# A change to a kernel

A Trainium2 kernel in Tile for eight cores. Each change is traced through the code before it is run; then its result is given, and at the end why.

## The inputs

From the reference program:

~~~python
kernel_name = 'mk_seq_preln_d1_jaxref_r4_cb5bee'
~~~

The reference program's inputs, by name, type and shape, before any split over the cores:

~~~text
L0_attn_x: bfloat16 [16, 1024, 256]
L0_attn_W_ret: bfloat16 [256, 256]
L0_attn_b_ret: bfloat16 [256]
L0_attn_ln1_scale: bfloat16 [256]
L0_attn_ln1_bias: bfloat16 [256]
L0_attn_W1: bfloat16 [256, 1024]
L0_attn_b1: bfloat16 [1024]
L0_attn_W2: bfloat16 [1024, 256]
L0_attn_b2: bfloat16 [256]
L0_attn_ln2_scale: bfloat16 [256]
L0_attn_ln2_bias: bfloat16 [256]
L0_ffn_W_fc: bfloat16 [1024, 256]
L0_ffn_ln_w: bfloat16 [1024]
L0_ffn_ln_b: bfloat16 [1024]
L0_ffn_W_proj: bfloat16 [256, 1024]
~~~

## The kernel

This version passes the check below. Parts that the changes do not touch are left out, as marked.

~~~python
from contextlib import ExitStack
from concourse import bass, mybir
from concourse.libnrt import PhysicalAddress, get_dma_mask_from_physical, logical_to_physical_core_id
BF = mybir.dt.bfloat16
F32 = mybir.dt.float32
ACT = mybir.ActivationFunctionType
ALU = mybir.AluOpType
MESH = ("core_a", "core_b", "hbm")
# ... lines 9 to 16 stand in the diff
    return {"L0_attn_x": (MESH, None, None)}
def phys_core(arm, rank):
    lg = arm.logical - arm.logical % 8 + rank
    return logical_to_physical_core_id(lg, arm.node_id_4, trn_type="TRN2")
def route(arm):
    rank = arm.logical % 8
    dst = phys_core(arm, 0)
    mask = get_dma_mask_from_physical(phys_core(arm, rank), dst)
    return rank, PhysicalAddress.from_phys(dst), mask
class Buf:
    def __init__(self, pool, name):
        self.pool, self.name, self.h, self.ops = pool, name, None, []
# ... lines 29 to 35 stand in the diff
        self.ops = []
        self.last = {}
        self.pools = {}
    def pool(self, name, n):
# ... lines 40 to 46 stand in the diff
        o.scratch = any(b.name in SCRATCH for b in [*reads, *writes] for b in [b if isinstance(b, Buf) else b[0]])
        norm = lambda accs: [(a, None) if isinstance(a, Buf) else a for a in accs]
        for b, part in norm(reads):
            for (bb, pp), st in self.last.items():
                if bb is b and (part is None or pp is None or part == pp):
                    o.preds.update(st[0])
        for b, part in norm(writes):
            for (bb, pp), st in self.last.items():
                if bb is b and (part is None or pp is None or part == pp):
                    o.preds.update(st[0])
                    o.preds.update(st[1])
        for b, part in norm(reads):
            self.last.setdefault((b, part), [set(), set()])[1].add(o)
            o.bufs.add(b)
# ... lines 61 to 66 stand in the diff
        for b in o.bufs:
            b.ops.append(o)
        self.ops.append(o)
        return o
    def lat(self, a, b):
        return self.SAME[a] if a == b else 180
    def schedule(self):
        for o in reversed(self.ops):
# ... lines 75 to 139 stand in the diff
def build(pr, K):
    pools = {"u": 2, "uT": 2, "tT": 3, "wT": 4, "zT": 2, "zn": 2, "hT": 3, "aT": 3, "p2": 2, "o": 2, "v": 2, "vT": 4,
             "st": 8, "mv": 8, "ve": 8, "rs": 8, "sm": 8, **BANKS}
    for n, c in pools.items():
        pr.pool(n, c)
    B = lambda pool, name: pr.buf(pool, name)
    V = lambda eng: {"DVE": K.nc.vector, "ACT": K.nc.scalar, "POOL": K.nc.gpsimd}[eng]
    MM = 0.513
# ... lines 148 to 154 stand in the diff
    load("ldwret", w["wret"], None, 131072, lambda: K.load_w("wret"))
    load("ldx1", xg[1], 0, 262144, lambda: K.load_x(1, 0))
    load("ldw1", w["w1"], None, 524288, lambda: K.load_w("w1"))
    load("ldg2", w["g2"], None, 65536, lambda: K.load_bc("g2"))
    load("ldbl2", w["bl2"], None, 65536, lambda: K.load_bc("bl2"))
    load("ldwfc", w["wnat"], 0, 524288, lambda: K.load_w("wfc"))
    load("ldwp", w["wnat"], 1, 524288, lambda: K.load_w("wp"))
    load("ldw2", w["w2"], None, 524288, lambda: K.load_w("w2"))
    load("ldx2", xg[2], 0, 262144, lambda: K.load_x(2, 0))
    for u in range(len(UNITS[3])):
        load(f"ldx3_{u}", xg[3], u, 262144 * UNITS[3][u] / 4, lambda u=u: K.load_x(3, u))
    vt = B("tr", "vt")
# ... lines 167 to 201 stand in the diff
            nm = f"A{g}_{ui}"
            js = list(range(nj))
# ... lines 204 to 223 stand in the diff
                ups[:, 0:256 * nj].rearrange("p (k j q) -> p k j q", k=2, j=nj)), reads=[ups], writes=[uT], lag=lag)
            zT, wT = B("zT", "zT" + nm), B("wT", "wT" + nm)
            for n in range(2):
                rp, tT = B("mm", f"rp{nm}_{n}"), B("tT", f"tT{nm}_{n}")
                def mm(e, rp=rp, uT=uT, n=n, N=N):
                    for k in range(2):
                        K.nc.tensor.matmul(rp[:, 0:N], K.wret[:, k, n * P:(n + 1) * P], uT[:, k, 0:N],
                                           start=(k == 0), stop=(k == 1))
                pr.op(f"rp{nm}_{n}", {"PE": 2 * N * MM}, mm, reads=[uT, w["wret"]], writes=[rp], lag=lag)
                pr.op(f"tanh{nm}_{n}", {"ACT": 144 + .833 * N}, lambda e, rp=rp, tT=tT, n=n, N=N: K.nc.scalar.activation(
                    tT[:, 0:N], rp[:, 0:N], ACT.Tanh, bias=K.hbret[:, n:n + 1], scale=0.125),
                    reads=[rp, w["vecs"]], writes=[tT], lag=lag, mode="tanh")
                fresh = g % 2 == 0 and ui == 0
                pw, pn = (None, 0) if fresh else prev_w
                def scan(e, tT=tT, wT=wT, n=n, N=N, pw=pw, pn=pn):
                    init = -2.0 if pw is None else pw[:, n, pn - 1:pn]
                    K.nc.vector.tensor_tensor_scan(wT[:, n, 0:N], K.half[:, 0:N], tT[:, 0:N], init, op0=ALU.mult, op1=ALU.add)
                pr.op(f"scan{nm}_{n}", {"DVE": 66 + 2.08 * N + (0 if fresh else 60)}, scan,
                      reads=[tT] + ([] if fresh else [(pw, n)]), writes=[(wT, n)], lag=lag)
            prev_w = (wT, N)
            pr.op("z" + nm, {"DVE": 66 + N / .96}, lambda e, zT=zT, uT=uT, wT=wT, N=N: K.nc.vector.tensor_tensor(
                zT[:, :, 0:N], uT[:, :, 0:N], wT[:, :, 0:N], op=ALU.add), reads=[uT, (wT, 0), (wT, 1)], writes=[zT], lag=lag)
            zps = B("tr", "zps" + nm)
            def t_z(e, zT=zT, zps=zps, nj=nj, N=N):
                zv = zT[:, :, 0:N].rearrange("d k (p j) -> d k j p", j=nj)
                pv = zps[:, 0:256 * nj].rearrange("p (j d) -> p j d", j=nj)
                for j in range(nj):
                    for k in range(2):
                        K.nc.tensor.transpose(pv[:, j, k * P:(k + 1) * P], zv[:, k, j, :], K.ident[:])
# ... lines 253 to 269 stand in the diff
                                           bias=K.hbias[:, k:k + 1], scale=K.vcol("L0_attn_ln1_scale", k))
            pr.op("h" + nm, {"ACT": 2 * (237 + .833 * N)}, h_of, reads=[nps, w["vecs"]], writes=[(hT[g], ui)], lag=lag)
            j0 += nj
    vT, x1 = {}, [B(None, f"x1_{g}") for g in range(4)]
    b1p = B(None, "b1p")
    def b1_fold():
        bp = B("tok", "b1ps")
        def fn(e):
            for m in range(8):
                for k in range(2):
                    K.nc.tensor.matmul(bp[:, m:m + 1], K.w1[:, k, m * P:(m + 1) * P], K.b2v[:, k:k + 1],
                                       start=(k == 0), stop=(k == 1))
        pr.op("b1mm", {"PE": 900}, fn, reads=[w["w1"], w["vecs"]], writes=[bp], lag=-1e6)
# ... lines 283 to 289 stand in the diff
            def mm(e, ap=ap, m=m):
                for k in range(2):
                    K.nc.tensor.matmul(ap[:], K.w1[:, k, m * P:(m + 1) * P], hT[g][:, k, :], start=(k == 0), stop=(k == 1))
            pr.op(f"ap{g}_{m}", {"PE": 1024 * MM}, mm, reads=[hT[g], w["w1"]], writes=[ap], lag=lag)
            pr.op(f"gel{g}_{m}", {"ACT": 571}, lambda e, ap=ap, m=m: K.nc.scalar.activation(
                aT[:, m, :], ap[:], ACT.Gelu_apprx_tanh, bias=K.b1p[:, m:m + 1]), reads=[ap, b1p], writes=[(aT, m)], lag=lag, mode="tanh")
        o = B("o", f"o{g}")
        vT[g] = B("vT", f"vT{g}")
        mv = B("mv", f"mvo{g}")
        for j in range(4):
            fp = B("tok", f"fp{g}_{j}")
            def mm(e, fp=fp, j=j):
                for m in range(8):
                    K.nc.tensor.matmul(fp[:, 0:256], aT[:, m, j * P:(j + 1) * P], K.w2[:, m, :], start=(m == 0), stop=(m == 7))
                    if m == 0:
                        for k in range(2):
# ... lines 306 to 346 stand in the diff
            pr.op(f"abs{i}", {"ACT": 1893}, lambda e, i=i: K.nc.scalar.activation(
                K.lt[:, i], K.wnat[:, i], ACT.Abs, accum_out=K.sums[:, i:i + 1]), reads=[(w["wnat"], i)], writes=[(L, i), (sums, i)], lag=lag)
        for i in range(2):
            gp = B("tok", f"gp{i}")
            pr.op(f"gp{i}", {"PE": 120}, lambda e, gp=gp, i=i: K.nc.tensor.matmul(
                gp[:, 0:1], K.ones32[:], K.sums[:, i:i + 1], start=True, stop=True), reads=[(sums, i)], writes=[gp], lag=lag)
            def fthr(e, gp=gp, i=i):
# ... lines 354 to 372 stand in the diff
        for hh in range(2):
            tp = B("tr", f"ptp{hh}")
            def t_p(e, tp=tp, hh=hh):
                src = K.gt[:, 1].rearrange("p (k h) -> p k h", k=2)
                for m in range(4):
# ... lines 378 to 384 stand in the diff
                K.wps[:, hh * 4:hh * 4 + 4], K.wpT[:, hh * 4:hh * 4 + 4],
                K.vecs_of("L0_ffn_ln_w", hh * 4, 4).unsqueeze(2).to_broadcast([P, 4, 256]), op=ALU.mult),
                reads=[(T, hh), w["vecs"]], writes=[(wps, hh)], lag=lag)
        lnbb = B(None, "lnbb")
        pr.op("lnbb", {"POOL": 980}, lambda e: K.nc.gpsimd.tensor_copy(
            K.lnbb[:], K.vecs_of("L0_ffn_ln_b", 0, 8).unsqueeze(2).to_broadcast([P, 8, P])), reads=[w["vecs"]], writes=[lnbb], lag=lag)
        cp, kp, cb = B("tok", "cp"), B("tok", "kp"), B(None, "cb")
        def f_cp(e):
            for m in range(8):
                K.nc.tensor.matmul(cp[:, 0:256], K.avg[:], K.wps[:, m, :], start=(m == 0), stop=(m == 7))
        pr.op("cp", {"PE": 1100}, f_cp, reads=[wps], writes=[cp], lag=lag)
        pr.op("cb", {"ACT": 358}, lambda e: K.nc.scalar.activation(K.cb[:], cp[:, 0:256], ACT.Identity, bias=K.dith[:]),
              reads=[cp], writes=[cb], lag=lag)
        def f_kp(e):
            for m in range(8):
                K.nc.tensor.matmul(kp[:, 0:256], K.lnbb[:, m, :], K.wpT[:, m, :], start=(m == 0), stop=(m == 7))
        pr.op("kp", {"PE": 1100}, f_kp, reads=[T, lnbb], writes=[kp], lag=lag)
        pr.op("crow", {"ACT": 264}, lambda e: K.nc.scalar.copy(K.crow[:], kp[:, 0:256]), reads=[kp], writes=[crow], lag=lag)
        for hh in range(2):
            pr.op(f"wpc{hh}", {"POOL": 2050}, lambda e, hh=hh: K.nc.gpsimd.tensor_tensor(
# ... lines 405 to 411 stand in the diff
            def mm(e, pp=pp, m=m):
                for k in range(2):
                    K.nc.tensor.matmul(pp[:], K.wfcT[:, k, m, :], vT[g][:, k, :], start=(k == 0), stop=(k == 1))
            pr.op(f"pp{g}_{m}", {"PE": 1024 * MM}, mm, reads=[vT[g], wfcT], writes=[pp], lag=lag)
            pr.op(f"erf{g}_{m}", {"ACT": 478}, lambda e, pp=pp, m=m: K.nc.scalar.activation(pT[:, m, :], pp[:], ACT.Gelu),
                  reads=[pp], writes=[(pT, m)], lag=lag, mode="erf")
            alts = {"POOL": 1107} if m in (0, 2, 4) else {"DVE": 335}
            pr.op(f"sq{g}_{m}", alts, lambda e, m=m: V(e).tensor_tensor(
                p2[:, m, :], pT[:, m, :], pT[:, m, :], op=ALU.mult), reads=[(pT, m)], writes=[(p2, m)], lag=lag)
        j0 = 0
        for ui, nj in enumerate(UNITS[g]):
            for j in range(j0, j0 + nj):
                yp = B("tok", f"yp{g}_{j}")
                def mm(e, yp=yp, j=j):
                    for m in range(8):
                        K.nc.tensor.matmul(yp[:, 0:257], pT[:, m, j * P:(j + 1) * P], K.wpc[:, m, :], start=(m == 0), stop=(m == 7))
# ... lines 428 to 434 stand in the diff
                pr.op(f"smb{g}_{j}", {"DVE": 69}, lambda e, sm=sm: K.nc.vector.tensor_tensor(
                    sm[:, 2:3], sm[:, 0:1], sm[:, 0:1], op=ALU.mult), writes=[sm], lag=lag)
                pr.op(f"smc{g}_{j}", {"DVE": 70}, lambda e, sm=sm: K.nc.vector.scalar_tensor_tensor(
                    sm[:, 3:4], sm[:, 1:2], EPS, sm[:, 2:3], op0=ALU.add, op1=ALU.subtract), writes=[sm], lag=lag)
                pr.op(f"rsy{g}_{j}", {"POOL": 505}, lambda e, sm=sm, rs=rs: K.nc.gpsimd.tensor_tensor(
                    rs[:, 0:1], sm[:, 3:4], K.mhalf[:, 0:1], op=ALU.pow), reads=[sm], writes=[rs], lag=lag)
                pr.op(f"y{g}_{j}", {"DVE": 396}, lambda e, yp=yp, rs=rs, j=j: K.nc.vector.scalar_tensor_tensor(
                    K.x1[g][:, j, :], yp[:, 0:256], rs[:, 0:1], K.x1[g][:, j, :], op0=ALU.mult, op1=ALU.add),
                    reads=[yp, rs], writes=[(x1[g], j)], lag=lag)
            pr.op(f"out{g}_{ui}", {"POOL": 700}, lambda e, ui=ui, j0=j0, nj=nj: K.deliver(g, ui, j0, nj),
                  reads=[(x1[g], j) for j in range(j0, j0 + nj)], lag=lag, delay=6000)
            j0 += nj
    stage_a(0)
    b1_fold()
    stage_a(1)
    stage_a(2)
    stage_a(3)
    prep()
    for g in range(4):
# ... lines 454 to 460 stand in the diff
    nc = tc.nc
    out, x = outs[0], ins["L0_attn_x"]
    pr = Program()
    K = Kernel()
    K.nc = nc
    build(pr, K)
    order = pr.schedule()
    with (
        tc.tile_pool(name="const", bufs=1) as const,
        tc.tile_pool(name="ps", bufs=1, space=bass.MemoryType.PSUM) as ps,
# ... lines 471 to 477 stand in the diff
                if pn in BANKS:
                    t = ps.tile([P, 1024] if pn == "tr" else [P, 512], BF if pn == "tr" else F32, name=f"{pn}{i}")
                else:
                    t = const.tile(shapes[pn], F32 if pn in ("st", "mv", "ve", "rs", "sm") else BF, name=f"{pn}{i}")
                handles[pn, i] = t
        for b, i in pr.slot_of.items():
            b.h = handles[b.pool, i]
        def C(name, shape, dt=BF):
            t = const.tile(shape, dt, name=name)
            setattr(K, name, t)
            return t
        K.xg = [const.tile([P, 4, 256], BF, name=f"xg{g}") for g in range(4)]
        K.x1 = [const.tile([P, 4, 256], BF, name=f"x1_{g}") for g in range(4)]
        C("rows", [32, P]); C("wret", [P, 2, 256]); C("w1", [P, 2, 1024]); C("w2", [P, 8, 256])
        bc = {n: C(n, [P, 256]) for n in ("g2", "bl2", "crow")}
        C("wfcT", [P, 2, 8, P]); C("wpc", [P, 8, 257])
        C("ident", [P, P]); C("half", [P, 512]); C("mhalf", [P, 4], F32); C("ones32", [P, P], F32)
        C("avg", [P, P]); C("onec", [P, 1]); C("dith", [P, 1], F32); C("vecs", [P, 32], F32)
        C("hbret", [P, 2], F32); C("hbias", [P, 2], F32); C("b2v", [P, 2]); C("b1p", [P, 8], F32)
        C("sums", [P, 2], F32); C("thr", [P, 4], F32); C("cb", [P, 256], F32); C("lnbb", [P, 8, P])
        every = const.tile([P, 7, 4, 1024], BF, name="every")
        sv = every[:].rearrange("p a b c -> p (a b c)")
        K.wnat = sv[:, 0:4096].rearrange("p (i n) -> p i n", i=2)
        K.gt = sv[:, 4096:8192].rearrange("p (i n) -> p i n", i=2)
        K.lt = sv[:, 8192:12288].rearrange("p (i n) -> p i n", i=2)
        K.wpT = sv[:, 12288:14336].rearrange("p (m d) -> p m d", m=8)
        K.wps = sv[:, 14336:16384].rearrange("p (m d) -> p m d", m=8)
        base = {}
        for g in range(4):
            s0 = (g % 2) * 512
            for ui, nj in enumerate(UNITS[g]):
                base[g, ui] = (g // 2, s0, nj, sum(UNITS[g][:ui]))
                s0 += 128 * nj
        def load_x(g, ui):
            b, s0, nj, j0 = base[g, ui]
            nc.sync.dma_start(out=K.xg[g][:, j0:j0 + nj, :],
                              in_=x[b, s0:s0 + 128 * nj, :].rearrange("(p j) d -> p j d", p=P))
        K.load_x = load_x
        vec_at = {}
        def load_rows():
            r0 = 0
            for nm, n in (("L0_attn_b_ret", 2), ("L0_attn_b1", 8), ("L0_attn_ln1_scale", 2), ("L0_attn_ln1_bias", 2),
                          ("L0_attn_b2", 2), ("L0_ffn_ln_w", 8), ("L0_ffn_ln_b", 8)):
                vec_at[nm] = r0
                nc.scalar.dma_start(out=K.rows[r0:r0 + n, :], in_=ins[nm].rearrange("(k p) -> k p", p=P))
                r0 += n
        K.load_rows = load_rows
        def load_w(n):
            src, dst = {
                "wret": (ins["L0_attn_W_ret"].rearrange("(k p) n -> p k n", p=P), K.wret[:]),
                "w1": (ins["L0_attn_W1"].rearrange("(k p) f -> p k f", p=P), K.w1[:]),
                "w2": (ins["L0_attn_W2"].rearrange("(m p) d -> p m d", p=P), K.w2[:]),
                "wfc": (ins["L0_ffn_W_fc"].rearrange("(m p) d -> p m d", p=P), K.wnat[:, 0].rearrange("p (m d) -> p m d", m=8)),
                "wp": (ins["L0_ffn_W_proj"].rearrange("(k p) h -> p k h", p=P), K.wnat[:, 1].rearrange("p (k h) -> p k h", k=2)),
            }[n]
            nc.sync.dma_start(out=dst, in_=src)
        K.load_w = load_w
        def load_bc(n):
            nm = {"g2": "L0_attn_ln2_scale", "bl2": "L0_attn_ln2_bias"}[n]
            nc.gpsimd.dma_start(out=bc[n][:], in_=ins[nm][:].partition_broadcast(P))
        K.load_bc = load_bc
        K.bcj = lambda n, nj: bc[n][:].unsqueeze(1).to_broadcast([P, nj, 256])
        K.vcol = lambda nm, k: K.vecs[:, vec_at[nm] + k:vec_at[nm] + k + 1]
        K.vecs_of = lambda nm, k, n: K.vecs[:, vec_at[nm] + k:vec_at[nm] + k + n]
        K.vecs8 = lambda nm: K.vecs_of(nm, 0, 8)
        def finish_vecs(vt):
            nc.vector.tensor_copy(K.vecs[:], vt[:, 0:32])
            nc.vector.tensor_scalar(K.hbret[:], K.vecs_of("L0_attn_b_ret", 0, 2), 0.5, None, op0=ALU.mult)
            nc.vector.tensor_copy(K.b2v[:], K.vecs_of("L0_attn_b2", 0, 2))
            nc.vector.tensor_tensor(K.hbias[:], K.vecs_of("L0_attn_ln1_bias", 0, 2), K.vecs_of("L0_attn_b2", 0, 2), op=ALU.add)
        K.finish_vecs = finish_vecs
        n_out = sum(len(u) for u in UNITS)
        with ExitStack() as gather:
            cc = None
            sent = []
            def deliver(g, ui, j0, nj):
                b, s0, _, _ = base[g, ui]
                sem = cc.sems[len(sent)]
                sent.append(g)
                y = K.x1[g][:, j0:j0 + nj, :].rearrange("p j d -> p (j d)")
                land = every[:, :, g, j0 * 256:(j0 + nj) * 256]
                og = out.rearrange("(r b) s d -> r b s d", b=2)[:, b, s0:s0 + 128 * nj, :].rearrange(
                    "r (p j) d -> r p (j d)", p=P)
                for arm in tc.SwitchCoreId([mybir.EngineType.Pool, mybir.EngineType.SP], n=256):
                    rank, dst, mask = route(arm)
                    if rank == 0:
# ... lines 564 to 567 left out
                        nc.sync.dma_start(out=og[0], in_=y)
                        nc.sync.dma_start(out=og[1:8].rearrange("r p f -> p r f"), in_=land)
                    else:
                        cc.remote_dma(land[:, rank - 1], y, remote_sem=sem, pid=dst.pnc,
                                      routing_id=dst.rid, dma_engine_mask=mask)
# ... lines 573 to 577 left out
            nc.vector.memset(K.mhalf[:], -0.5)
# ... lines 579 to 581 left out
            nc.gpsimd.memset(K.wpc[:, :, 256:257], 1.0)
            nc.gpsimd.iota(K.dith[:], pattern=[[0, 1]], base=0, channel_multiplier=1, allow_small_or_imprecise_dtypes=True)
            nc.vector.tensor_scalar(K.dith[:], K.dith[:], 63.5, -2.0 ** -14, op0=ALU.subtract, op1=ALU.mult)
            nc.scalar.activation(K.sums[:, 0:1], K.mhalf[:, 0:1], ACT.Gelu_apprx_tanh)
            with tc.manual_schedule():
                left = sum(o.scratch for o in order)
                for o in order:
                    if cc is None and left == 0:
                        cc = gather.enter_context(tc.collective(
                            replica_groups=[list(range(8))], shared_outs=[every[:]], sems=n_out))
                    o.fn(o.eng)
                    left -= o.scratch
~~~

## The check

Each version is built for the chip and then run in the instruction-level simulator with its race detector on. The run must end, and the outputs must be finite and agree with the reference within bounds. A version can fail by a data race, a semaphore race, a deadlock, NaN or inf, wrong values, a read of memory that it has not written, or a refusal by the build. The simulator fills memory that was never written with NaN and refuses most reads of bytes that still belong to an earlier tile. Tile gives a tile its slot at its first write; tiles of one tag take their slots in the order in which the code first writes them, while other ready work may be reordered; a deadlock over slots is found when the kernel is built.

## Change 1, to the kernel above

~~~diff
--- before.py
+++ after.py
@@ -9,8 +9,9 @@
 EPS = 1e-5
 P = 128
 UNITS = ((2, 2), (4,), (4,), (2, 2))
-GROUP_LAG = 16000
+LAG = {"A": [0, 16000, 32000, 48000], "B": [0, 16000, 32000, 48000], "C": [0, 16000, 32000, 48000], "prep": [12000]}
 TABLE_LOAD = 1283
+LOOKAHEAD = 150
 SCRATCH = ("wnat", "gt", "lt", "wpT", "wps")
 BANKS = {"mm": 3, "tok": 3, "tr": 2}
 def input_shard_spec():
@@ -29,7 +30,7 @@
     def __getitem__(self, idx):
         return self.h[idx]
 class Op:
-    __slots__ = ("name", "alts", "fn", "preds", "succs", "bufs", "prio", "mode", "start", "end", "eng", "rank", "lag", "delay", "idx", "scratch")
+    __slots__ = ("name", "alts", "fn", "preds", "succs", "bufs", "prio", "mode", "start", "end", "eng", "rank", "lag", "delay", "idx", "scratch", "at", "new")
 class Program:
     SAME = {"PE": 0, "ACT": 125, "DVE": 125, "POOL": 80, "SP": 0, "DMA": 0}
     def __init__(self):
@@ -40,7 +41,7 @@
         self.pools[name] = n
     def buf(self, pool, name):
         return Buf(pool, name)
-    def op(self, name, alts, fn, reads=(), writes=(), lag=0.0, delay=0, mode=None):
+    def op(self, name, alts, fn, reads=(), writes=(), lag=0.0, delay=0, mode=None, after=()):
         o = Op()
         o.name, o.alts, o.fn, o.lag, o.delay, o.mode = name, alts, fn, lag, delay, mode
         o.preds, o.succs, o.bufs, o.start, o.idx = set(), set(), set(), None, len(self.ops)
@@ -61,6 +62,7 @@
         for b, part in norm(writes):
             self.last[(b, part)] = [{o}, set()]
             o.bufs.add(b)
+        o.preds.update(after)
         o.preds.discard(o)
         for p in o.preds:
             p.succs.add(o)
@@ -75,65 +77,58 @@
             o.rank = min(o.alts.values()) + max((s.rank + 150 for s in o.succs), default=0)
             o.prio = o.lag - o.rank
         free = {e: 0 for e in self.SAME}
-        slots = {p: [None] * n for p, n in self.pools.items()}
+        slots = {p: [0] * n for p, n in self.pools.items()}
         left = {o: len(o.preds) for o in self.ops}
-        ready = [o for o in self.ops if not left[o]]
+        uses = {b: len(b.ops) for o in self.ops for b in o.bufs}
         self.slot_of = {}
         table = "tanh"
-        order = []
+        order, ready = [], []
+        def arrive(o):
+            o.at = [(max([p.end + self.lat(p.eng, e) for p in o.preds], default=0), e, dur) for e, dur in o.alts.items()]
+            o.new = [b for b in o.bufs if b.pool is not None]
+            ready.append(o)
+        for o in self.ops:
+            if not left[o]:
+                arrive(o)
         while ready:
-            best = None
+            cands = []
             for o in ready:
-                need = {}
-                ok = True
                 t_slot = 0
-                taken = []
-                for b in o.bufs:
-                    if b.pool is None or b in self.slot_of:
-                        continue
-                    cand = None
-                    for i, occ in enumerate(slots[b.pool]):
-                        if (b.pool, i) in taken:
-                            continue
-                        if occ is None:
-                            ft = 0
-                        elif all(x.start is not None for x in occ.ops):
-                            ft = max(x.end for x in occ.ops) + 180
-                        else:
-                            continue
-                        if cand is None or ft < cand[0]:
-                            cand = (ft, i)
-                    if cand is None:
-                        ok = False
-                        break
-                    need[b] = cand[1]
-                    taken.append((b.pool, cand[1]))
-                    t_slot = max(t_slot, cand[0])
-                if not ok:
-                    continue
-                for e, dur in o.alts.items():
-                    t = max([t_slot] + [p.end + self.lat(p.eng, e) for p in o.preds])
-                    s = max(t, free[e])
-                    if o.mode and o.mode != table:
-                        s += TABLE_LOAD
-                    key = (s, o.prio, s + dur, o.idx)
-                    if best is None or key < best[0]:
-                        best = (key, o, e, dur, need)
-            assert best is not None, "no operation can start: " + ", ".join(o.name for o in ready[:20])
-            key, o, e, dur, need = best
-            o.start, o.eng = key[0], e
+                for b in o.new:
+                    if b not in self.slot_of:
+                        t = min((t for t in slots[b.pool] if t is not None), default=None)
+                        if t is None:
+                            break
+                        t_slot = max(t_slot, t)
+                else:
+                    for t, e, dur in o.at:
+                        s = max(t, t_slot, free[e])
+                        if o.mode and o.mode != table:
+                            s += TABLE_LOAD
+                        cands.append((s, o.prio, o.idx, o, e, dur))
+            assert cands, "no operation can start: " + ", ".join(o.name for o in ready[:20])
+            first = min(cands)
+            limit = first[0] + LOOKAHEAD
+            s, _, _, o, e, dur = min((c for c in cands if c[4] == first[4] and c[0] <= limit), key=lambda c: (c[1], c[0], c[2]))
+            o.start, o.eng = s, e
             table = o.mode or table
-            free[e] = key[0] + dur
+            free[e] = s + dur
             o.end = free[e] + o.delay
-            for b, i in need.items():
-                slots[b.pool][i] = b
-                self.slot_of[b] = i
+            for b in o.new:
+                if b not in self.slot_of:
+                    i = min((t, i) for i, t in enumerate(slots[b.pool]) if t is not None)[1]
+                    slots[b.pool][i] = None
+                    self.slot_of[b] = i
+            for b in o.bufs:
+                uses[b] -= 1
+                if not uses[b] and b.pool is not None:
+                    slots[b.pool][self.slot_of[b]] = max(x.end for x in b.ops) + 180
             order.append(o)
             ready.remove(o)
-            for s in o.succs:
-                left[s] -= 1
-                if not left[s]:
-                    ready.append(s)
+            for n in o.succs:
+                left[n] -= 1
+                if not left[n]:
+                    arrive(n)
         assert len(order) == len(self.ops)
         order.sort(key=lambda o: (o.start, o.idx))
         return order
@@ -148,7 +143,7 @@
     xg = [B(None, f"xg{g}") for g in range(4)]
     w = {n: B(None, n) for n in ("rows", "wret", "wnat", "w1", "w2", "g2", "bl2", "vecs")}
     def load(name, buf, part, nbytes, fn, eng="SP"):
-        pr.op(name, {"DMA": nbytes / 330.0}, lambda e, fn=fn: fn(), writes=[(buf, part)], delay=1950, lag=-1e6 + len(pr.ops))
+        pr.op(name, {"DMA": nbytes / 330.0}, lambda e, fn=fn: fn(), writes=[(buf, part)], delay=1950, lag=-1e8 + 1e6 * len(pr.ops))
     for u in range(len(UNITS[0])):
         load(f"ldx0_{u}", xg[0], u, 262144 * UNITS[0][u] / 4, lambda u=u: K.load_x(0, u))
     load("ldrows", w["rows"], None, 60000, lambda: K.load_rows())
@@ -167,35 +162,37 @@
     pr.op("vecsT", {"PE": 60}, lambda e: K.nc.tensor.transpose(vt[:, 0:32], K.rows[:, :], K.ident[0:32, 0:32]),
           reads=[w["rows"]], writes=[vt], lag=-1e6)
     pr.op("vecs", {"DVE": 300}, lambda e: K.finish_vecs(vt), reads=[vt], writes=[w["vecs"]], lag=-1e6)
-    def stats(nm, src, parts, js, dst, lag, psum=False):
-        st = B("st", "st" + nm)
+    def stats(nm, src, parts, js, dst, lag):
+        for j in js:
+            st = B("st", f"st{nm}_{j}")
+            pr.op(f"st{nm}_{j}", {"DVE": 335}, lambda e, st=st, j=j: K.nc.vector.bn_stats(st[:], src(j)),
+                  reads=parts(j), writes=[st], lag=lag)
+            pr.op(f"ag{nm}_{j}", {"DVE": 75}, lambda e, st=st, j=j: K.nc.vector.bn_aggr(dst[:, j, :], st[:]),
+                  reads=[st], writes=[(dst, j)], lag=lag)
+    def rstd(nm, mv, js, scale, eps, lag):
+        rs, nm_ = B("rs", "rs" + nm), B("ve", "ve" + nm)
+        j0, j1 = js[0], js[-1] + 1
         def fn(e):
-            prev = None
-            for j in js:
-                K.nc.vector.bn_stats(st[:, j, :], src(j))
-                if prev is not None:
-                    K.nc.vector.bn_aggr(dst[:, prev, :], st[:, prev, :])
-                prev = j
-            K.nc.vector.bn_aggr(dst[:, prev, :], st[:, prev, :])
-        return pr.op("st" + nm, {"DVE": 410 * len(js) + 130}, fn, reads=parts, writes=[st, dst], lag=lag)
-    def rstd(nm, mv, js, scale, eps, lag):
-        ve, rs = B("ve", "ve" + nm), B("rs", "rs" + nm)
-        j0, j1 = js[0], js[-1] + 1
-        pr.op("ve" + nm, {"DVE": 71}, lambda e: K.nc.vector.tensor_scalar(
-            ve[:, j0:j1], mv[:, j0:j1, 1], eps, scale, op0=ALU.add, op1=ALU.mult), reads=[mv], writes=[ve], lag=lag)
-        pr.op("rs" + nm, {"POOL": 345 + 160 * len(js)}, lambda e: K.nc.gpsimd.tensor_tensor(
-            rs[:, j0:j1], ve[:, j0:j1], K.mhalf[:, j0:j1], op=ALU.pow), reads=[ve], writes=[rs], lag=lag)
+            p = K.nc.gpsimd
+            if scale == 1.0:
+                p.tensor_scalar(rs[:, j0:j1], mv[:, j0:j1, 1], eps, -0.5, op0=ALU.add, op1=ALU.pow)
+            else:
+                p.tensor_scalar(rs[:, j0:j1], mv[:, j0:j1, 1], eps, scale, op0=ALU.add, op1=ALU.mult)
+                p.tensor_tensor(rs[:, j0:j1], rs[:, j0:j1], K.mhalf[:, j0:j1], op=ALU.pow)
+            p.tensor_scalar(nm_[:, j0:j1], mv[:, j0:j1, 0], -1.0, None, op0=ALU.mult)
+            p.tensor_tensor(nm_[:, j0:j1], nm_[:, j0:j1], rs[:, j0:j1], op=ALU.mult)
+        pr.op("rs" + nm, {"POOL": 545 + 160 * len(js)}, fn, reads=[mv], writes=[rs, nm_], lag=lag)
         return rs
     def normalize(nm, dst, src, parts, wparts, js, mv, rs, lag, cost=256):
-        def fn(e):
-            for j in js:
-                K.nc.vector.tensor_scalar(dst(j), src(j), mv[:, j, 0:1], rs[:, j:j + 1], op0=ALU.subtract, op1=ALU.mult)
-        pr.op("n" + nm, {"DVE": cost * len(js)}, fn, reads=[*parts, mv, rs], writes=wparts, lag=lag)
+        for j in js:
+            pr.op(f"n{nm}_{j}", {"DVE": cost}, lambda e, j=j: K.nc.vector.tensor_scalar(
+                dst(j), src(j), mv[:, j, 0:1], rs[:, j:j + 1], op0=ALU.subtract, op1=ALU.mult),
+                reads=[*parts(j), (mv, j), rs], writes=wparts(j), lag=lag)
     hT = {}
     prev_w = None
     def stage_a(g):
         nonlocal prev_w
-        lag = g * GROUP_LAG
+        lag = LAG["A"][g]
         hT[g] = B("hT", f"hT{g}")
         j0 = 0
         for ui, nj in enumerate(UNITS[g]):
@@ -204,20 +201,21 @@
             N = 128 * nj
             xj = lambda j, g=g, j0=j0: K.xg[g][:, j0 + j, :]
             mv = B("mv", "mv" + nm)
-            stats(nm, xj, [(xg[g], ui)], js, mv, lag)
+            stats(nm, xj, lambda j, g=g, ui=ui: [(xg[g], ui)], js, mv, lag)
             rs = rstd(nm, mv, js, 1.0 / 16, EPS, lag)
             u = B("u", "u" + nm)
-            normalize(nm, lambda j, u=u: u[:, j, :], xj, [(xg[g], ui)], [u], js, mv, rs, lag)
-            pr.op("xb" + nm, {"POOL": 70 + 500 * nj}, lambda e, g=g, j0=j0, nj=nj: K.nc.gpsimd.tensor_tensor(
-                K.xg[g][:, j0:j0 + nj, :], K.xg[g][:, j0:j0 + nj, :], K.bcj("bl2", nj), op=ALU.add),
-                reads=[w["bl2"]], writes=[(xg[g], ui)], lag=lag + 6000)
+            normalize(nm, lambda j, u=u: u[:, j, :], xj, lambda j, g=g, ui=ui: [(xg[g], ui)], lambda j, u=u: [(u, j)], js, mv, rs, lag)
+            for i in range(0, nj, 2):
+                pr.op(f"xb{nm}_{i}", {"POOL": 1107}, lambda e, g=g, a=j0 + i: K.nc.gpsimd.tensor_tensor(
+                    K.xg[g][:, a:a + 2, :], K.xg[g][:, a:a + 2, :], K.bcj("bl2", 2), op=ALU.add),
+                    reads=[w["bl2"]], writes=[(xg[g], ui)], lag=lag + 6000)
             ups = B("tr", "ups" + nm)
-            def t_u(e, u=u, ups=ups, nj=nj):
-                pv = ups[:, 0:256 * nj].rearrange("p (k j q) -> p k j q", k=2, j=nj)
-                for k in range(2):
-                    for j in range(nj):
+            for j in range(nj):
+                def t_u(e, u=u, ups=ups, nj=nj, j=j):
+                    pv = ups[:, 0:256 * nj].rearrange("p (k j q) -> p k j q", k=2, j=nj)
+                    for k in range(2):
                         K.nc.tensor.transpose(pv[:, k, j, :], u[:, j, k * P:(k + 1) * P], K.ident[:])
-            pr.op("tu" + nm, {"PE": 2 * nj * 70}, t_u, reads=[u], writes=[ups], lag=lag)
+                pr.op(f"tu{nm}_{j}", {"PE": 140}, t_u, reads=[(u, j)], writes=[(ups, j)], lag=lag)
             uT = B("uT", "uT" + nm)
             pr.op("uT" + nm, {"ACT": 51 + 213 * nj}, lambda e, uT=uT, ups=ups, nj=nj: K.nc.scalar.copy(
                 uT[:, :, 0:128 * nj].rearrange("d k (p j) -> d k j p", j=nj),
@@ -253,17 +251,17 @@
             pr.op("tz" + nm, {"PE": 2 * nj * 70}, t_z, reads=[zT], writes=[zps], lag=lag)
             zj = lambda j, zps=zps: zps[:, j * 256:(j + 1) * 256]
             mv = B("mv", "mvz" + nm)
-            stats("z" + nm, zj, [zps], js, mv, lag)
+            stats("z" + nm, zj, lambda j, zps=zps: [zps], js, mv, lag)
             rs = rstd("z" + nm, mv, js, 1.0, 16 * EPS, lag)
             zn = B("zn", "zn" + nm)
-            normalize("z" + nm, lambda j, zn=zn: zn[:, j, :], zj, [zps], [zn], js, mv, rs, lag, cost=319)
+            normalize("z" + nm, lambda j, zn=zn: zn[:, j, :], zj, lambda j, zps=zps: [zps], lambda j, zn=zn: [(zn, j)], js, mv, rs, lag, cost=319)
             nps = B("tr", "nps" + nm)
-            def t_n(e, zn=zn, nps=nps, nj=nj):
-                pv = nps[:, 0:256 * nj].rearrange("p (k j q) -> p k j q", k=2, j=nj)
-                for k in range(2):
-                    for j in range(nj):
+            for j in range(nj):
+                def t_n(e, zn=zn, nps=nps, nj=nj, j=j):
+                    pv = nps[:, 0:256 * nj].rearrange("p (k j q) -> p k j q", k=2, j=nj)
+                    for k in range(2):
                         K.nc.tensor.transpose(pv[:, k, j, :], zn[:, j, k * P:(k + 1) * P], K.ident[:])
-            pr.op("tn" + nm, {"PE": 2 * nj * 70}, t_n, reads=[zn], writes=[nps], lag=lag)
+                pr.op(f"tn{nm}_{j}", {"PE": 140}, t_n, reads=[(zn, j)], writes=[(nps, j)], lag=lag)
             def h_of(e, g=g, nps=nps, nj=nj, N=N, j0=j0):
                 for k in range(2):
                     K.nc.scalar.activation(hT[g][:, k, j0 * P:j0 * P + N], nps[:, k * N:(k + 1) * N], ACT.Identity,
@@ -283,7 +281,7 @@
         pr.op("b1p", {"DVE": 80}, lambda e: K.nc.vector.tensor_tensor(
             K.b1p[:], K.vecs8("L0_attn_b1"), bp[:, 0:8], op=ALU.subtract), reads=[bp, w["vecs"]], writes=[b1p], lag=-1e6)
     def stage_b(g):
-        lag = g * GROUP_LAG
+        lag = LAG["B"][g]
         aT = B("aT", f"aT{g}")
         for m in range(8):
             ap = B("mm", f"ap{g}_{m}")
@@ -306,41 +304,43 @@
                             K.nc.tensor.matmul(fp[:, k * P:(k + 1) * P], hT[g][:, k, j * P:(j + 1) * P], K.ident[:],
                                                start=False, stop=False, skip_group_check=True)
             pr.op(f"fp{g}_{j}", {"PE": 8 * 256 * MM + 140}, mm, reads=[aT, w["w2"], hT[g]], writes=[fp], lag=lag)
-            st = B("st", f"sto{g}_{j}")
-            def fn(e, st=st, fp=fp, j=j):
-                K.nc.vector.bn_stats(st[:, 0, :], fp[:, 0:256])
-            pr.op(f"sto{g}_{j}", {"DVE": 331}, fn, reads=[fp], writes=[st], lag=lag)
-            pr.op(f"ago{g}_{j}", {"DVE": 75}, lambda e, st=st, j=j: K.nc.vector.bn_aggr(mv[:, j, :], st[:, 0, :]),
-                  reads=[st], writes=[(mv, j)], lag=lag)
+            stats(f"o{g}", lambda j, fp=fp: fp[:, 0:256], lambda j, fp=fp: [fp], [j], mv, lag)
             pr.op(f"oev{g}_{j}", {"ACT": 264}, lambda e, fp=fp, j=j: K.nc.scalar.copy(o[:, j, :], fp[:, 0:256]),
                   reads=[fp], writes=[(o, j)], lag=lag)
         js = [0, 1, 2, 3]
         rs = rstd(f"o{g}", mv, js, 1.0, EPS, lag)
-        normalize(f"o{g}", lambda j: o[:, j, :], lambda j: o[:, j, :], [o], [o], js, mv, rs, lag)
-        pr.op(f"g2_{g}", {"DVE": 602}, lambda e: K.nc.vector.tensor_tensor(o[:], o[:], K.bcj("g2", 4), op=ALU.mult),
-              reads=[w["g2"]], writes=[o], lag=lag)
-        pr.op(f"x1_{g}", {"DVE": 602}, lambda e: K.nc.vector.tensor_tensor(K.x1[g][:], o[:], K.xg[g][:], op=ALU.add),
-              reads=[o, xg[g]], writes=[x1[g]], lag=lag)
+        normalize(f"o{g}", lambda j: o[:, j, :], lambda j: o[:, j, :], lambda j: [(o, j)], lambda j: [(o, j)], js, mv, rs, lag)
+        for i in range(2):
+            sl = slice(2 * i, 2 * i + 2)
+            rows = [2 * i, 2 * i + 1]
+            pr.op(f"g2_{g}_{i}", {"DVE": 335}, lambda e, sl=sl: K.nc.vector.tensor_tensor(
+                o[:, sl, :], o[:, sl, :], K.bcj("g2", 2), op=ALU.mult), reads=[w["g2"]], writes=[(o, j) for j in rows], lag=lag)
+            pr.op(f"x1_{g}_{i}", {"DVE": 335}, lambda e, sl=sl: K.nc.vector.tensor_tensor(
+                K.x1[g][:, sl, :], o[:, sl, :], K.xg[g][:, sl, :], op=ALU.add),
+                reads=[(o, j) for j in rows] + [xg[g]], writes=[(x1[g], j) for j in rows], lag=lag)
         mv2 = B("mv", f"mvx{g}")
         xj = lambda j: K.x1[g][:, j, :]
-        stats(f"x{g}", xj, [x1[g]], js, mv2, lag)
+        stats(f"x{g}", xj, lambda j: [(x1[g], j)], js, mv2, lag)
         rs2 = rstd(f"x{g}", mv2, js, 1.0, EPS, lag)
         v = B("v", f"v{g}")
-        normalize(f"v{g}", lambda j: v[:, j, :], xj, [x1[g]], [v], js, mv2, rs2, lag)
+        normalize(f"v{g}", lambda j: v[:, j, :], xj, lambda j: [(x1[g], j)], lambda j: [(v, j)], js, mv2, rs2, lag)
         vps = B("tr", f"vps{g}")
-        def t_v(e):
-            pv = vps[:].rearrange("p (k j q) -> p k j q", k=2, j=4)
-            for k in range(2):
-                for j in range(4):
+        for j in range(4):
+            def t_v(e, j=j):
+                pv = vps[:].rearrange("p (k j q) -> p k j q", k=2, j=4)
+                for k in range(2):
                     K.nc.tensor.transpose(pv[:, k, j, :], v[:, j, k * P:(k + 1) * P], K.ident[:])
-        pr.op(f"tv{g}", {"PE": 560}, t_v, reads=[v], writes=[vps], lag=lag)
+            pr.op(f"tv{g}_{j}", {"PE": 140}, t_v, reads=[(v, j)], writes=[(vps, j)], lag=lag)
         pr.op(f"vT{g}", {"ACT": 904}, lambda e: K.nc.scalar.copy(vT[g][:], vps[:].rearrange("p (k n) -> p k n", k=2)),
               reads=[vps], writes=[vT[g]], lag=lag)
-        pr.op(f"xc{g}", {"POOL": 2073}, lambda e: K.nc.gpsimd.tensor_tensor(K.x1[g][:], K.x1[g][:], K.bcj("crow", 4), op=ALU.add),
-              reads=[crow], writes=[x1[g]], lag=lag + 8000)
+        for i in range(2):
+            sl = slice(2 * i, 2 * i + 2)
+            pr.op(f"xc{g}_{i}", {"POOL": 1107}, lambda e, sl=sl: K.nc.gpsimd.tensor_tensor(
+                K.x1[g][:, sl, :], K.x1[g][:, sl, :], K.bcj("crow", 2), op=ALU.add),
+                reads=[crow], writes=[(x1[g], 2 * i), (x1[g], 2 * i + 1)], lag=lag + 8000)
     wfcT, wpc, crow = B(None, "wfcT"), B(None, "wpc"), B(None, "crow")
     def prep():
-        lag = PREP_LAG
+        lag = LAG["prep"][0]
         G, L, T = B(None, "gt"), B(None, "lt"), B(None, "wpT")
         sums, thr = B(None, "sums"), B(None, "thr")
         for i in range(2):
@@ -354,19 +354,22 @@
                 K.nc.vector.tensor_scalar(K.thr[:, 2 * i:2 * i + 1], gp[:, 0:1], 0.5 / 262144, 0.5e-6, op0=ALU.mult, op1=ALU.add)
                 K.nc.vector.tensor_scalar(K.thr[:, 2 * i + 1:2 * i + 2], K.thr[:, 2 * i:2 * i + 1], -1.0, None, op0=ALU.mult)
             pr.op(f"thr{i}", {"DVE": 270}, fthr, reads=[gp], writes=[(thr, i)], lag=lag)
-            pr.op(f"gt{i}", {"DVE": 663}, lambda e, i=i: K.nc.vector.tensor_scalar(
-                K.gt[:, i], K.wnat[:, i], K.thr[:, 2 * i:2 * i + 1], None, op0=ALU.is_gt), reads=[(thr, i), (w["wnat"], i)], writes=[(G, i)], lag=lag)
+            og = pr.op(f"gt{i}", {"DVE": 663}, lambda e, i=i: K.nc.vector.tensor_scalar(
+                K.gt[:, i], K.wnat[:, i], K.thr[:, 2 * i:2 * i + 1], None, op0=ALU.is_gt), reads=[(thr, i), (w["wnat"], i)], writes=[(G, (i, 0)), (G, (i, 1))], lag=lag)
             pr.op(f"lt{i}", {"DVE": 663}, lambda e, i=i: K.nc.vector.tensor_scalar(
                 K.lt[:, i], K.wnat[:, i], K.thr[:, 2 * i + 1:2 * i + 2], None, op0=ALU.is_lt), reads=[(thr, i), (w["wnat"], i)], writes=[(L, i)], lag=lag)
-            pr.op(f"q{i}", {"DVE": 1135}, lambda e, i=i: K.nc.vector.tensor_tensor(
-                K.gt[:, i], K.gt[:, i], K.lt[:, i], op=ALU.subtract), reads=[(L, i)], writes=[(G, i)], lag=lag)
+            for hh in range(2):
+                sl = slice(hh * 1024, hh * 1024 + 1024)
+                pr.op(f"q{i}_{hh}", {"POOL": 2073}, lambda e, i=i, sl=sl: K.nc.gpsimd.tensor_tensor(
+                    K.gt[:, i, sl], K.gt[:, i, sl], K.lt[:, i, sl], op=ALU.subtract), reads=[(L, i)], writes=[(G, (i, hh))],
+                    after=[og], lag=lag)
         for k in range(2):
             tp = B("tr", f"wtp{k}")
             def t_w(e, tp=tp, k=k):
                 src = K.gt[:, 0].rearrange("p (m d) -> p m d", m=8)
                 for m in range(8):
                     K.nc.tensor.transpose(tp[:, m * P:(m + 1) * P], src[:, m, k * P:(k + 1) * P], K.ident[:])
-            pr.op(f"twf{k}", {"PE": 560}, t_w, reads=[(G, 0)], writes=[tp], lag=lag)
+            pr.op(f"twf{k}", {"PE": 560}, t_w, reads=[(G, (0, 0)), (G, (0, 1))], writes=[tp], lag=lag)
             pr.op(f"wfcT{k}", {"ACT": 904}, lambda e, tp=tp, k=k: K.nc.scalar.copy(
                 K.wfcT[:, k], tp[:].rearrange("p (m q) -> p m q", m=8)), reads=[tp], writes=[(wfcT, k)], lag=lag)
         wps = B(None, "wps")
@@ -378,7 +381,7 @@
                     for k in range(2):
                         mm = hh * 4 + m
                         K.nc.tensor.transpose(tp[:, m * 256 + k * P:m * 256 + (k + 1) * P], src[:, k, mm * P:(mm + 1) * P], K.ident[:])
-            pr.op(f"twp{hh}", {"PE": 560}, t_p, reads=[(G, 1)], writes=[tp], lag=lag)
+            pr.op(f"twp{hh}", {"PE": 560}, t_p, reads=[(G, (1, 0)), (G, (1, 1))], writes=[tp], lag=lag)
             pr.op(f"wpT{hh}", {"ACT": 904}, lambda e, tp=tp, hh=hh: K.nc.scalar.copy(
                 K.wpT[:, hh * 4:hh * 4 + 4], tp[:].rearrange("p (m d) -> p m d", m=4)), reads=[tp], writes=[(T, hh)], lag=lag)
             pr.op(f"wps{hh}", {"POOL": 1850}, lambda e, hh=hh: K.nc.gpsimd.tensor_tensor(
@@ -405,7 +408,7 @@
                 K.wpc[:, hh * 4:hh * 4 + 4, 0:256], K.wps[:, hh * 4:hh * 4 + 4],
                 K.cb[:].unsqueeze(1).to_broadcast([P, 4, 256]), op=ALU.subtract), reads=[(wps, hh), cb], writes=[(wpc, hh)], lag=lag)
     def stage_c(g):
-        lag = g * GROUP_LAG
+        lag = LAG["C"][g]
         pT, p2 = B("aT", f"pT{g}"), B("p2", f"p2{g}")
         for m in range(8):
             pp = B("mm", f"pp{g}_{m}")
@@ -428,7 +431,7 @@
                     for m in range(8):
                         K.nc.tensor.matmul(yp[:, 257:258], p2[:, m, j * P:(j + 1) * P], K.onec[:], start=False,
                                            stop=(m == 7), skip_group_check=True)
-                pr.op(f"yp{g}_{j}", {"PE": 8 * 257 * MM + 280}, mm, reads=[pT, p2, wpc], writes=[yp], lag=lag)
+                pr.op(f"yp{g}_{j}", {"PE": 8 * 257 * MM + 280}, mm, reads=[pT, p2, wpc, crow], writes=[yp], lag=lag)
                 sm, rs = B("sm", f"sm{g}_{j}"), B("rs", f"rsy{g}_{j}")
                 pr.op(f"sma{g}_{j}", {"DVE": 75}, lambda e, sm=sm, yp=yp: K.nc.vector.tensor_scalar(
                     sm[:, 0:2], yp[:, 256:258], 1.0 / 1024, None, op0=ALU.mult), reads=[yp], writes=[sm], lag=lag)
@@ -454,7 +457,6 @@
         stage_b(g)
     for g in range(4):
         stage_c(g)
-PREP_LAG = 12000
 class Kernel:
     pass
 def kernel(tc, ins, outs):
@@ -471,7 +473,7 @@
     ):
         shapes = {"u": [P, 4, 256], "uT": [P, 2, 512], "tT": [P, 512], "wT": [P, 2, 512], "zT": [P, 2, 512], "zn": [P, 4, 256],
                   "hT": [P, 2, 512], "aT": [P, 8, 512], "p2": [P, 8, 512], "o": [P, 4, 256], "v": [P, 4, 256],
-                  "vT": [P, 2, 512], "st": [P, 4, 6], "mv": [P, 4, 2], "ve": [P, 4], "rs": [P, 4], "sm": [P, 4]}
+                  "vT": [P, 2, 512], "st": [P, 6], "mv": [P, 4, 2], "ve": [P, 4], "rs": [P, 4], "sm": [P, 4]}
         handles = {}
         for pn, n in pr.pools.items():
             for i in range(n):
~~~

### Trace

1. The hunks in order.
 - Constants: `LAG` tables replace `GROUP_LAG`; `LOOKAHEAD` is added.
 - `Op` gains slots `at` and `new`; `op()` gains `after`.
 - `schedule()` is rewritten: slots hold free times, `uses` counts remaining users, and choice is by priority within 150 ns.
 - `load` gets priorities `-1e8 + 1e6 * len(pr.ops)`.
 - `stats` is split per j, with `st` now `[P, 6]`; `rstd` moves wholly to Pool and writes `rs` and a `ve` tile `nm_`; `normalize` is split per j.
 - Stage A: `xb` in pairs; `tu`, `tn` per j into tag `tr`.
 - Stage B: `stats` for `fp`; `g2_`, `x1_`, `xc` in halves; `tv` per j.
 - Prep: `G` parts become `(i, hh)`; subtraction `q` moves to Pool in halves.
 - Stage C: `yp` also reads `crow`. `PREP_LAG` goes.

2. Can the new scheduler emit an op before its predecessor? `o.at` takes `p.end + self.lat(...)` over all preds, and `arrive` runs only when `left` reaches 0. Latencies are at least 0 and every duration is positive, so start is strictly later than each predecessor's start. The final sort on `(o.start, o.idx)` keeps that order. Choosing a later candidate only pushes `free[e]` forward.

3. Can two live buffers receive one slot? A claim sets `slots[b.pool][i] = None`, and the index returns only when `uses[b]` hits 0, with time `max(x.end ...) + 180`. `uses` is filled from `len(b.ops)`, and each op is appended once per buffer because `o.bufs` is a set. Example: tag `tr`, two slots: `upsA0_0` is claimed by its first `tu` and returned after `tuA0_0_0`, `tuA0_0_1` and `uTA0_0`, three users. A new claimant starts at or after that time, so its own place in the emission order agrees with reuse.

4. If one op had two new buffers of one tag, `t_slot` would see one slot only. Multi-buffer ops: `rs...` claims `rs` and `ve`; `n..` claims `u`, `zn` or `v` only; `scan` claims `wT`, with `pw` already placed; `sq` claims `p2`; `rsy` claims `rs`. No tag is doubled.

5. Does `min(cands)` ever compare two `Op` objects? Ties to `o.idx` happen only for the same object, which tuple comparison treats as equal by identity; then the engine string decides. `for ... else` skips the append after `break`, as needed.

6. Could partial holding leave "no operation can start"? New early claims: `tu_0` takes a `tr` slot before the other j are normalized, but those write a `u` already claimed, needing no `tr`. `tn_0` may hold `nps` while `zps` holds the other slot; remaining `nz` write a claimed `zn`, so both drain. One wider cycle would need two `ups` awaiting `uT`, two units awaiting `zT`, and two awaiting `tr`: all six units, in inverted order. Earlier groups win at near-equal starts through lags of 0, 16000, 32000, 48000. That full inversion is not excluded by a printed line, but nothing printed drives the schedule there.

7. `tok`, three slots: `y` needs `xc`, `xc` needs `crow`, and `crow` needs `kp`, which needs a `tok`. Could three `yp` block it? `reads=[pT, p2, wpc, crow]` makes every `yp` follow `crow`, which closes that cycle. An `fp` is released by `st` and `oev`; `oev` needs one of two `o`, freed through `x1_` without a further `tok` only once all four `fp` of its group have run.

8. Part tracking. `agA0_0_0` writes `(mv, 0)`, and `rs` reads `mv` with part None, matching every part: both j for the unit, all four for g1. `n` j=3 reads `(mv, 3)` and `rs`. `tu_j` reads `(u, j)` and writes `(ups, j)`; `uT` reads whole `ups`. For stage B, j=0: `oev` writes `(o, 0)`, `n` reads and writes it, `g2_0_0` writes parts 0 and 1, `x1_0_0` reads them. The last trip i=1 handles 2 and 3.

9. `x1` order: `stx` and `nv` read `(x1, j)`; `xc{g}_{i}` writes parts 2i and 2i+1, so it follows the readers; `y` writes `(x1, j)` later and takes `xc` as predecessor. `out` reads those j parts.

10. `xb` with nj=4 runs i=0 and 2 on `a=j0+i`; with nj=2 only i=0. Slices `[P, 2, 256]` agree with `bcj("bl2", 2)`. Both write `(xg, ui)` after the stage A readers; `x1_` reads whole `xg[g]`, so it sees both halves.

11. Values in `rstd`. Stage A, scale 1/16: `(var + eps) / 16`, then `pow` with `mhalf`, as before. Scale 1.0: `(var + eps) ** -0.5` in one `tensor_scalar`; multiplication by 1 vanishes. For `z`, eps is `16 * EPS`, same as the old call. `nm_` is `-mean * rs` and has no reader, so it cannot alter an output.

12. Pool legality. `mv`, `rs`, `ve` are SBUF F32; `gt`, `lt` are SBUF bf16. The Trainium skill's PSUM page says GpSimd cannot touch PSUM, and no moved Pool op does: `z` statistics from `zps` stay on `nc.vector`. `pow` is already run on Pool; the skill does not say whether immediate `pow` in a Pool `tensor_scalar` differs, and no printed line bars it. The in-place chain needs semaphores, which Tile derives from its tiles.

13. Prep: `gt0` writes `(G, (0, 0))` and `(G, (0, 1))`; `q0_0` covers columns 0 to 1023, `q0_1` 1024 to 2047, each following `gt0` and `lt0`. `twf` reads both parts, `twp` both of row 1. Results are -1, 0 and 1, exact in bf16.

14. Transposes: does splitting j harm the bank? Each writes 128 contiguous bf16 at an even offset. The Trainium skill's PSUM page says such aligned pairs land in place and overwrite; cleared bits change no data. `tr` is `[P, 1024]` bf16, 2048 bytes, one bank.

15. Closures: `stats` binds `st` and `j`, and `src`, `dst` are parameters; `fp=fp` is bound in its lambdas. `t_u`, `t_n`, `t_v` bind j. `st[:]` is `[P, 6]`, consistent with its new shape. Rebinding `mv` in stage A leaves earlier parameters intact.

16. Scratch and the collective: `q` touches `gt`, so it counts in `left`. Every scratch chain reaches `crow` or `wpc`, hence `yp`, `y`, then `out`; `cc` is therefore open before the first `deliver`. `vec_at` is filled by `load_rows`, ahead of `vecs` and all `vcol` users.

17. Weighing: no certain fault was found. The largest residual risk is a slot cycle on `tr` in step 6, next the Pool immediate `pow`. The riskiest new access is the per-j sharing of `ups`, closed by `reads=[ups]` matching all parts. The forecast is a pass.

Verdict before the run: it passes the check (chance of passing: 82 in 100).

### Result

The version was refused by the build.

~~~text
AssertionError: tensor_scalar on nc.gpsimd: op0=add and op1=pow must each be one of bypass, add, subtract, mult, max, min, is_equal, is_gt, is_ge, is_le, is_lt, the Pool engine's TENSOR_SCALAR op set (neuron-cc: NCC_IXCG966 "Instruction engine check failed (Pool)"; a bit-vector op pair is a Vector-engine-only form there, NCC_IBIR766). not_equal and the bit-vector ops run on nc.vector.tensor_scalar; divide, pow, mod and abs_max on neither engine's tensor_scalar
~~~

## Trying a fix

The message refuses a `tensor_scalar` on `nc.gpsimd` with `op0=add` and `op1=pow`: `pow` is outside Pool's op set for that instruction. Only one printed line has that pair, the `scale == 1.0` arm of `rstd`, which the change added. The z statistics of stage A and both `rstd` calls of stage B pass scale 1.0 and take that arm; stage A's first call passes 1/16 and takes the other. Step 12 named this use of `pow` but let it stand. A repair has to supply the power by an accepted instruction. The other arm already does: add and mult, then `tensor_tensor` with `K.mhalf`, the form that `rsy` uses. Taking it for every scale keeps the work on Pool. The remaining Pool `tensor_scalar`, for `nm_`, uses only mult.

~~~diff
--- before.py
+++ after.py
@@ -175,9 +175,6 @@
         def fn(e):
             p = K.nc.gpsimd
-            if scale == 1.0:
-                p.tensor_scalar(rs[:, j0:j1], mv[:, j0:j1, 1], eps, -0.5, op0=ALU.add, op1=ALU.pow)
-            else:
-                p.tensor_scalar(rs[:, j0:j1], mv[:, j0:j1, 1], eps, scale, op0=ALU.add, op1=ALU.mult)
-                p.tensor_tensor(rs[:, j0:j1], rs[:, j0:j1], K.mhalf[:, j0:j1], op=ALU.pow)
+            p.tensor_scalar(rs[:, j0:j1], mv[:, j0:j1, 1], eps, scale, op0=ALU.add, op1=ALU.mult)
+            p.tensor_tensor(rs[:, j0:j1], rs[:, j0:j1], K.mhalf[:, j0:j1], op=ALU.pow)
             p.tensor_scalar(nm_[:, j0:j1], mv[:, j0:j1, 0], -1.0, None, op0=ALU.mult)
             p.tensor_tensor(nm_[:, j0:j1], nm_[:, j0:j1], rs[:, j0:j1], op=ALU.mult)
~~~

Every `rstd` call now issues add and mult, then a `tensor_tensor` power, all forms that Pool accepts. Multiplying by 1.0 changes no value, and `K.mhalf` has four columns for at most four statistics. No tile, slot or dependency of the schedule changes, and the schedule was completed before the refused call. The refusal stopped the build early, so a race or wrong value in the other hunks could still show; the trace gives no concrete one. Chance of passing: 88 in 100.

The patched version passed the check.

The run confirms that the build accepts the two-step form and that the patched version passes in the simulator; it was not run on a chip. The patch cures the fault and keeps `rstd` on Pool. It gives up only the one-instruction power for scale 1.0. It adds no order between operations and leaves no other place to mend. The change's other hunks passed together with it; no run tested one alone.

## Why change 1 failed

The rule comes from the message: an op must be in the set allowed for its instruction on its engine, whatever the schedule. Before the change, `rstd` did its add and mult on `K.nc.vector` and left to Pool only a `tensor_tensor` power against `K.mhalf`. That split protected these lines, since no `tensor_scalar` there carried a power.

On a chip. The build refuses this version, so no program exists and nothing reaches a chip.

The trace in hindsight. Step 12 met the line and let it go, with "`pow` is already run on Pool" and "no printed line bars it". It assumed that an op accepted in one Pool instruction is accepted in another. The printed code hinted otherwise: both old uses, in `rstd` and in `rsy`, are `tensor_tensor` with an operand `K.mhalf` filled with -0.5, and the `else` arm kept that detour beside the new shortcut. The exact op set is not printed before the run's message, but whoever knows the builder's rules could apply it to this line.

Step 11 approved the arithmetic of the line, which was right, without asking whether the instruction exists. Step 17 put the immediate `pow` below a slot cycle on `tr`, though the refusal does not depend on the schedule. The patched version keeps the new scheduler, and its pass shows no such cycle there.

Step 16 says that every scratch chain reaches `crow` or `wpc`; the chain of `gt` row 0 reaches `yp` through `wfcT` and `pp` instead, which leaves its conclusion standing.

To carry over. When a change moves an op to another instruction or another engine, check it against the set allowed for that instruction on that engine. Its acceptance elsewhere does not carry over: Pool's `tensor_tensor` takes `pow`, while by the message neither Pool's nor Vector's `tensor_scalar` does.
